# A change to a kernel

A Trainium2 kernel in raw Bass for eight cores. Each change is traced through the code before it is run; then its result is given, and at the end why.

## The inputs

The reference program's inputs, by name, type and shape, before any split over the cores:

~~~text
L0_attn_x: float32 [4, 1024, 128]
L0_attn_ln_w: float32 [128]
L0_attn_ln_b: float32 [128]
L0_attn_W_in: float32 [128, 512]
L0_attn_conv_w: float32 [256, 1, 4]
L0_attn_conv_b: float32 [256]
L0_attn_W_xproj: float32 [256, 136]
L0_attn_W_dt: float32 [8, 256]
L0_attn_b_dt: float32 [256]
L0_attn_A_log: float32 [256, 64]
L0_attn_D: float32 [256]
L0_attn_W_out: float32 [256, 128]
L0_ffn_wqkv: float32 [2, 128, 1536]
L0_ffn_q_scale: float32 [2, 64]
L0_ffn_k_scale: float32 [2, 64]
L0_ffn_wo: float32 [2, 512, 128]
L0_ffn_ln_g: float32 [2, 128]
L0_ffn_ln_b: float32 [2, 128]
L0_ffn_w1: float32 [2, 128, 682]
L0_ffn_b1: float32 [2, 682]
L0_ffn_w2: float32 [2, 341, 128]
L0_ffn_b2: float32 [2, 128]
L0_c: float32 [4, 128]
L0_wmod: float32 [128, 768]
~~~

## The kernel

This version passes the check below. Parts that the changes do not touch are left out, as marked.

~~~python
from contextlib import ExitStack
import numpy as np
import concourse.bass as bass
from concourse import mybir
F32 = mybir.dt.float32
BF16 = mybir.dt.bfloat16
ALU = mybir.AluOpType
ACT = mybir.ActivationFunctionType
AX = mybir.AxisListType.X
P = 128
BATCHES = 4
CORES = 8
# ... lines 13 to 15 left out
NC2 = L // BANK
# ... lines 17 to 22 left out
GRP = 32
NG = 2 * NS // GRP
LAYERS = 2
HEADS = 8
DH = 64
WIN = 64
PAIRS = HEADS // 2
INNER = HEADS * DH
HID = int(D * 4 * 2 / 3)
FB = 3
FROWS = [min(P, HID - P * f) for f in range(FB)]
OWN = 9 * WIN
REACH = LAYERS * (WIN + 2)
HALO = 4
LIVE = OWN + HALO
WARM = L - LIVE
OFF = L - OWN
LW = LIVE // NC2
KEPT = L - OWN
assert OWN - REACH + HALO >= KEPT and LIVE % NC2 == 0
AW = OWN + WIN
CW = AW // NC2
A0 = L - AW
NWIN = OWN // WIN
# ... lines 47 to 52 stand in the diff
TILES = BANK // P
T_BLOCKS = 4
T_PAIRS = T_BLOCKS // 2
# ... lines 56 to 72 left out
LN2 = float(np.log(2.0))
NORM_SHIFT = 20
# ... lines 75 to 82 left out
    def wait(self, k=None):
        self.eng.wait_ge(self.sem, self.k if k is None else k)
FFN_IN_ATTN = {7: [("wo", 0, 0)], 8: [("dev", 0, 0)], 9: [("var", 0, 0)], 11: [("norm", 0, 0)]}
FFN_BETWEEN = [[("ag", 0, 0), ("wo", 1, 0), ("ag", 0, 1), ("ag", 0, 2), ("dev", 1, 0), ("w2", 0, 0), ("var", 1, 0)],
# ... lines 87 to 96 stand in the diff
W2_BANKS = (3, 5)
def row_banks(ch, f, last):
    return (0, 1) if f == 1 and (ch == 0 or last) else (6, 7)
VECS = {"ln_w": 1, "ln_b": 1, "c": 1, "flag": 1, "conv_b": HALVES, "D": HALVES, "qk": 4 * LAYERS,
        "ln_g": LAYERS, "ln_b2": LAYERS, "b2": LAYERS, "b1": 2 * FB * LAYERS}
def adaln_block(nc, x, vecs, W_in, conv_w, W_xproj, W_dt, A_log, W_out, wqkv, wo, w1, w2, wmod,
                k_ident, k_centre, k_heads, k_spread, k_mask, k_tables, out):
    b_rows = nc.dram_tensor("b_rows", (NS, L), F32, kind="Internal").ap()
    c_rows = nc.dram_tensor("c_rows", (NS, UPRIGHT), F32, kind="Internal").ap()
    with ExitStack() as ctx:
        def sb(name, shape, dt=F32):
            return ctx.enter_context(nc.sbuf_tensor(name, shape, dt))
        def sem(name):
            return ctx.enter_context(nc.semaphore(name))
        ps = ctx.enter_context(nc.psum_tensor("ps", [P, 8, BANK], F32))
        def banks(first, n=NC2, rows=slice(0, P)):
            return ps[rows, first:first + n, :].rearrange("p a b -> p (a b)")
        ident = sb("ident", [P, P])
        ident16 = sb("ident16", [P, P], BF16)
        centre = sb("centre", [P, P])
        mean_col = sb("mean_col", [P, 1])
        ln_var = sb("ln_var", [P, NC2, CWIN])
        rstd = sb("rstd", [P, NC2, CWIN])
        minus_half = sb("minus_half", [P, 1])
        xT = sb("xT", [P, L])
        hres = sb("hres", [P, L])
        hf = sb("hf", [P, AW])
        lnA = sb("lnA", [P, L])
        lnB = sb("lnB", [P, L])
        fin = sb("fin", [P, AW])
        mod = sb("mod", [P, 6])
        gate = sb("gate", [P, 2])
        gtmp = sb("gtmp", [P, 2, 2])
        silu_c = sb("silu_c", [P, 1])
        vec_s = sb("vec_s", [P, sum(VECS.values())])
        at, col = {}, 0
        for name, width in VECS.items():
            at[name], col = vec_s[:, col:col + width], col + width
# ... lines 135 to 142 stand in the diff
        used = [0]
        def carve(n):
            a = arena[:, used[0]:used[0] + n]
            used[0] += n
            assert used[0] <= ARENA, used[0]
            return a
        def carve3(a, n):
            return carve(a * n).rearrange("p (a n) -> p a n", a=a)
        zs = carve3(HALVES, LIVE)
        zt = carve3(T_BLOCKS, DI)
        gated_t = carve3(T_BLOCKS, DI)
        up_C = [carve3(HALVES, UPRIGHT) for _ in range(2)]
        turned_C = [carve(2 * DI) for _ in range(TURNS)]
        xn = carve(L + TAPS - 1)
        w_in = carve(2 * DI)
        w_taps = carve3(TAPS, P)
        conv_cols = carve(TAPS)
        A = carve3(HALVES, NS)
        w_x = carve3(HALVES, RANK + 2 * NS)
# ... lines 162 to 193 left out
        first_weights = sb("first_weights", [P, 3 * INNER + 2 * INNER + PAIRS * D + 2 * HID + FB * D + 4 * AW])
# ... lines 195 to 198 left out
        weights = [layer_weights(take_first), layer_weights(carve)]
        w_qkv, w_rot, w_1 = ([w[k] for w in weights] for k in ("qkv", "rot", "1"))
        w_o = [w["o"].rearrange("p (a n) -> p a n", a=PAIRS) for w in weights]
        w_2 = [w["2"].rearrange("p (a n) -> p a n", a=FB) for w in weights]
        tables = [w["tables"].rearrange("p (a n) -> p a n", a=4) for w in weights]
        hs = carve(AW)
        fs = carve(AW)
        gbuf = carve3(FB, CW)
        abuf = carve3(FB, CW)
        qbd = carve(PAIRS * (NWIN + 1) * P).rearrange("p (a w n) -> p a w n", a=PAIRS, w=NWIN + 1)
        kT = carve3(PAIRS, AW)
        vtok = carve3(NWIN, INNER)
# ... lines 211 to 222 stand in the diff
        srec = carve3(2, PAIRS)
        fdev, fsq = lnB[:, 0:CW], lnB[:, BANK:BANK + CW]
        names = """consts_in mod_in mamba_in attn_in silu_c mod_ps mod_sb consts_ok prep_ok a_ok
            x_in ln_dev ln_sq ln_var_ps ln_eps ln_rstd ln_bc ln_kept hres_ok xn_ok xi_ps conv_ok xc_ps z_ps u_ok zs_ok
            dtr_ps dtr_ok bc_ps bc_ok b_out c_out c_in dt_ps sp_abs sp_y series_ok sp_ok du_ok up_free up_acc
# ... lines 228 to 234 stand in the diff
            vec_step act_step pool_step pool_series marks""".split()
        s = {n: sem(n) for n in names}
        b_in = [sem(f"b_in{k}") for k in range(ROWS_B)]
        norm_loads = [(centre[:], k_centre), (xT[:], x)]
        mod_loads = [(vec_s[:], vecs), (wmod_s, wmod), (ident[:], k_ident)]
# ... lines 240 to 261 left out
        def _(sp):
# ... lines 263 to 270 left out
            sp.dma_start(heads[:], k_heads).then_inc(s["consts_in"], 16)
# ... lines 272 to 290 left out
            for l in range(LAYERS):
                sp.wait_ge(s["v_ok"], ATILES * (l + 1) + 2)
                sp.dma_start(vtok[0:WIN, 1:NWIN:2, :], vtok[WIN:P, 0:NWIN - 1:2, :]).then_inc(s["v_moved"], 16)
                sp.dma_start(vtok[WIN:P, 1:NWIN:2, :], vtok[0:WIN, 2:NWIN:2, :]).then_inc(s["v_moved"], 16)
            for ch, (c0, c1) in enumerate(FCOLS):
                sp.wait_ge(s["end_ok"], ch + 1)
                sp.dma_start(out[:, c0 - WIN:c1 - WIN], xT[:, A0 + c0:A0 + c1]).then_inc(s["stored"], 16)
            sp.wait_ge(s["stored"], 16 * NC2)
        @block.tensor
        def _(pe):
# ... lines 301 to 305 left out
            def on_all_rows(bank, ch, width, tiles):
                for t in range(tiles):
                    mm = pe.matmul(ps[:, bank, t * width:(t + 1) * width],
                                   rstd[0:width, ch, t:t + 1].broadcast_to([width, P]), ident[0:width, 0:width],
# ... lines 310 to 321 left out
            def ln_roots(q):
                for ch in range(NC2):
                    pe.wait_ge(s["ln_rstd"], NC2 * q + ch + 1)
# ... lines 325 to 331 stand in the diff
            pe.wait_ge(s["silu_c"], 1)
            for j in range(6):
# ... lines 334 to 340 left out
            for ch in range(NC2):
                pe.wait_ge(s["xn_ok"], ch + 1)
                pe.matmul(ps[:, 2 + ch, :], w_in[:, P:DI], chunk(xn, ch, first=TAPS - 1), start=True, stop=True)\
                    .then_inc(s["xi_ps"], 1)
            for ch in range(NC2):
                for k in range(TAPS):
                    mm = pe.matmul(ps[:, ch, :], w_taps[:, k, :], chunk(xn, ch, first=k),
# ... lines 348 to 384 left out
            for b in range(T_BLOCKS):
                for m in range(HALVES):
                    mm = pe.matmul(ps[:, 5, b * NS:(b + 1) * NS], u[:, m, T0 + b * P:T0 + (b + 1) * P],
                                   w_x[:, m, RANK + NS:], start=(b == 0 and m == 0), stop=(m == HALVES - 1),
                                   skip_group_check=True)
# ... lines 390 to 414 left out
            def sum_pair(G, k):
                pe.wait_ge(s["ht_ok"], T_PAIRS * G + k + 1)
                pe.matmul(ps[:, k, :], ident[:], turned_C[(T_PAIRS * G + k) % TURNS], start=False, stop=False,
                          skip_group_check=True).then_inc(s["yt_acc"], 1)
            def sum_upright(G):
                pe.wait_ge(s["hc_ok"], G + 1)
                pe.wait_ge(s["dbu_ok"], min(G + 5, NS))
                pe.matmul(ps[:, UP_BANK, 0:HALVES * UPRIGHT], ident[:], up_C[G % 2].rearrange("p a n -> p (a n)"),
                          start=False, stop=False, skip_group_check=True).then_inc(s["y_up"], 1)
# ... lines 424 to 434 left out
            for k in range(T_PAIRS):
                pe.wait_ge(s["gated_t"], k + 1)
                for b in range(2):
                    for m in range(HALVES):
                        mm = pe.transpose(ps[:, 7 - 4 * k, m * DI + b * P:m * DI + (b + 1) * P],
                                          gated_t[:, 2 * k + b, m * P:(m + 1) * P], ident[:])
# ... lines 441 to 449 left out
            deviations(lambda ch: chunk(xT, ch, CW, A0), [(s["x1_ok"], ch + 1) for ch in range(NC2)])
            ln_variances(2)
            ln_roots(2)
# ... lines 453 to 459 stand in the diff
                pe.matmul(ps[:, st % 2, 0:c1 - c0], w_qkv[l][:, col:col + P], hs[:, c0:c1], start=True, stop=True)
                pe.matmul(ps[:, 2 + st % 2, 0:c1 - c0], w_rot[l][:, col:col + P], hs[:, c0:c1],
                          start=True, stop=True).then_inc(s["qk_ps"], 1)
            def values(l, t):
                n = ATILES * l + t
                pe.wait_ge(s["v_ok"], n + 1)
# ... lines 466 to 476 stand in the diff
                for w in range(max(ch * CWIN, 1), (ch + 1) * CWIN):
# ... lines 478 to 495 stand in the diff
                pe.wait_ge(s["exp_ok"], n + 1)
                if (w + 1) % CWIN in (0, 1):
                    pe.wait_ge(s["k_ok"], PAIRS * (NC2 * l + (w + 1) // CWIN + 1) + 1)
                pe.matmul(ps[:, n % 2, :], ident16[:], mask[:, min(w, 1), :], start=True, stop=False,
                          skip_group_check=True)
                for hp in range(PAIRS):
                    mm = pe.matmul(ps[:, n % 2, hp * P:(hp + 1) * P], qbd[:, hp, w + 1, :],
                                   kT[:, hp, w * WIN:(w + 2) * WIN], start=False, stop=True, skip_group_check=True)
                mm.then_inc(s["sim_ps"], 1)
            def turn(l, w):
# ... lines 506 to 508 left out
                for hp in range(PAIRS):
                    mm = pe.transpose(ps[:, 2 + n % 2, hp * P:(hp + 1) * P], pr[:, n % 2, hp * P:(hp + 1) * P], ident[:])
                mm.then_inc(s["pt_ps"], 1)
            def weigh(l, w):
# ... lines 513 to 522 left out
                mm.then_inc(s["o_ps"], 1)
            def ffn(l, what, ch, f):
                K = NC2 * l + ch
                c0, c1 = FCOLS[ch]
                width = c1 - c0
                if what == "wo":
                    pe.wait_ge(s["o_ok"], NWIN * l + c1 // WIN)
# ... lines 530 to 535 left out
                if what == "dev":
# ... lines 537 to 539 left out
                    pe.matmul(ps[:, 5, 0:width], centre[:], fs[:, c0:c1], start=True, stop=True).then_inc(s["f_dev"], 1)
                if what == "var":
                    pe.wait_ge(s["f_sq"], K + 1)
                    pe.wait_ge(s["f_kept"], K + 1)
                    variances(5, fsq, 0, WIN, width // WIN).then_inc(s["f_var"], 1)
                if what == "norm":
                    pe.wait_ge(s["f_rstd"], K + 1)
                    on_all_rows(5, ch, WIN, width // WIN).then_inc(s["f_bc"], 1)
                if what == "ag":
                    rows, o = FROWS[f], f * P
# ... lines 550 to 557 left out
                    pe.matmul(ps[0:rows, a_bank, 0:width], w_1[l][:, o:o + rows], fin[:, c0:c1], start=True, stop=True)
                    pe.matmul(ps[0:rows, g_bank, 0:width], w_1[l][:, HID + o:HID + o + rows], fin[:, c0:c1],
                              start=True, stop=True).then_inc(s["ag_ps"], 1)
                if what == "w2":
                    for k, rows in enumerate(FROWS):
                        pe.wait_ge(s["ff_ok"], FB * K + k + 1)
                        mm = pe.matmul(ps[:, W2_BANKS[ch], 0:width], w_2[l][0:rows, k, :], abuf[0:rows, k, 0:width],
                                       start=(k == 0), stop=(k == FB - 1))
                    mm.then_inc(s["w2_ps"], 1)
            pe.wait_ge(s["attn_in"], 32)
            pe.wait_ge(s["consts_in"], 16)
            pe.wait_ge(s["ident16_ok"], 1)
            for l in range(LAYERS):
                pe.wait_ge(weights_in[l], 16 * N_LOADS)
                pe.wait_ge(weights_ok[l], N_SCALED)
# ... lines 573 to 583 stand in the diff
                    for piece in FFN_IN_PROJ.get(st, ()):
                        if l:
                            ffn(l - 1, *piece)
                scores(l, 0)
                for g in range(NWIN + 3):
# ... lines 589 to 592 left out
                    for piece in FFN_IN_ATTN.get(g, ()):
# ... lines 594 to 598 left out
                    for j in LATE_INV_AT.get(g, ()):
                        inverse(l, PAIRS + j)
# ... lines 601 to 606 left out
        def _(act):
            own = Steps(act, s["act_step"])
            def ln_squares(q):
                width, tiles = LN_TILES[q]
                for ch in range(NC2):
                    act.wait_ge(s["ln_dev"], NC2 * q + ch + 1)
                    act.activation(lnB[:, ch * BANK:ch * BANK + width * tiles], ps[:, 4 + ch, 0:width * tiles],
                                   ACT.Square).then_inc(s["ln_sq"], 1)
            def ln_eps(q):
                width, tiles = LN_TILES[q]
                for ch in range(NC2):
                    act.wait_ge(s["ln_var_ps"], NC2 * q + ch + 1)
                    act.activation(ln_var[0:width, ch, 0:tiles], ps[0:width, 6 + ch, 0:tiles], ACT.Identity,
                                   bias=epsv[0:width, 0:1]).then_inc(s["ln_eps"], 1)
# ... lines 621 to 626 left out
            for m, src, ready in ((1, u[:, 1, :], (s["conv_ok"], 1)), (0, banks(0), (s["xc_ps"], NC2))):
                act.wait_ge(*ready)
                act.activation(u[:, m, :], src, ACT.Silu, bias=at["conv_b"][:, m:m + 1]).then_inc(s["u_ok"], 1)
# ... lines 630 to 634 left out
            def rows_copy(ch):
                act.wait_ge(s["bc_ps"], ch + 1)
                act.copy(bc[:, ch * BANK:(ch + 1) * BANK], ps[:, 4 + ch, :]).then_inc(s["bc_ok"], 1)
            for m in range(HALVES):
# ... lines 639 to 642 left out
                act.activation(spY[:, m, :], spY[:, m, :], ACT.Exp, scale=-1.0).then_inc(s["sp_y"], 1)
            act.wait_ge(s["sp_y"], HALVES)
            table(act, LOG)
            for m in range(HALVES):
                act.activation(spL[:, m, :], spY[:, m, :], ACT.Ln, bias=epsv[:, 1:2]).then_inc(s["sp_ok"], 1)
            act.wait_ge(s["z_ps"], 1)
            act.copy(zt.rearrange("p a n -> p (a n)"), banks(6)).then_inc(s["zs_ok"], 1)
# ... lines 650 to 653 left out
            act.copy(C_cols.rearrange("p a n -> p (a n)"), ps[:, 5, 0:T_BLOCKS * NS]).then_inc(s["ct_ok"], 1)
            def decays(G, m):
                if G:
                    act.wait_ge(s["h_ok"], HALVES * (G - 1) + m + 1)
                act.activation(decay(m), steps[:, m, :], ACT.Exp, scale=A[:, m, G:G + 1]).then_inc(s["da_ok"], 1)
            def turned_outputs(G, k):
# ... lines 660 to 664 left out
                for b in range(2):
                    o = act.activation(turned_C[n % TURNS][:, b * DI:(b + 1) * DI], bank[:, b * DI:(b + 1) * DI], ACT.Copy,
                                       scale=C_cols[:, 2 * k + b, G:G + 1])
# ... lines 668 to 690 left out
            act.copy(zs[:, :, UPRIGHT:UPRIGHT + 2 * P], ps[:, 7, :].rearrange("p (a n) -> p a n", a=HALVES))\
                .then_inc(s["gated"], 1)
            ln_squares(2)
            ln_eps(2)
# ... lines 695 to 728 stand in the diff
                act.wait_ge(s["prob_ok"], n + 1)
                for hp in range(PAIRS):
                    cols = slice(hp * P, (hp + 1) * P)
                    e = act.activation(ex[:, n % 2, cols], ps[:, n % 2, cols], ACT.Exp, bias=nmax[:, n % 2, hp:hp + 1],
                                       scale=qinv[:, w + 1, hp:hp + 1])
                e.then_inc(s["exp_ok"], 1)
            def turned(l, w):
                n = NWIN * l + w
                act.wait_ge(s["pt_ps"], n + 3)
                act.wait_ge(s["o_ps"], n + 1)
                act.copy(pT[:, n % 2, :], ps[:, 2 + n % 2, :]).then_inc(s["pt_ok"], 1)
            def ffn(l, what, ch, f):
                K = NC2 * l + ch
                width = FCOLS[ch][1] - FCOLS[ch][0]
                if what == "dev":
                    act.wait_ge(s["f_dev"], K + 1)
                    act.activation(fsq[:, 0:width], ps[:, 5, 0:width], ACT.Square).then_inc(s["f_sq"], 1)
                if what == "var":
                    act.wait_ge(s["f_var"], K + 1)
                    tiles = width // WIN
                    act.activation(ln_var[0:WIN, ch, 0:tiles], ps[0:WIN, 5, 0:tiles], ACT.Identity,
                                   bias=epsv[0:WIN, 0:1]).then_inc(s["f_eps"], 1)
                if what == "ag":
                    rows = FROWS[f]
# ... lines 753 to 755 left out
                    act.activation(gbuf[0:rows, f, 0:width], ps[0:rows, row_banks(ch, f, l == LAYERS - 1)[1], 0:width],
                                   ACT.Gelu, bias=b1s[0:rows, l, 1, f:f + 1]).then_inc(s["g_ok"], 1)
            def prepare_weights(l, part):
                if part == 0:
                    act.wait_ge(weights_in[l], 16 * N_LOADS)
                if part < 2:
                    act.copy(head_halves(w_rot[l])[:, :, part, :], head_halves(w_qkv[l])[:, :, 1 - part, :])\
                        .then_inc(weights_ok[l], 1)
                else:
                    t = part - 2
                    act.activation(tables[l][:, t, :], tables[l][:, t, :], ACT.Copy, scale=qv[:, l, t:t + 1])\
                        .then_inc(weights_ok[l], 1)
            for name in ("v_ok", "sq_ok", "exp_ok", "pt_ok"):
# ... lines 769 to 782 stand in the diff
                        if l:
# ... lines 784 to 796 stand in the diff
                        table(act, GELU)
                    for piece in FFN_IN_ATTN.get(g, ()):
# ... lines 799 to 805 left out
        def _(dve):
            own = Steps(dve, s["vec_step"])
            def ln_cols(q, ch):
                width, tiles = LN_TILES[q]
                return slice(ch * BANK, ch * BANK + width * tiles)
# ... lines 811 to 815 left out
            def ln_end(q, dst, scale, shift, inc, off=0, chunks=range(NC2)):
                width, tiles = LN_TILES[q]
                n = width * tiles
                for ch in chunks:
                    cols = ln_cols(q, ch)
# ... lines 821 to 829 left out
                    else:
                        dve.tensor_scalar(part, lnA[:, cols], scale, shift, ALU.mult, ALU.add).then_inc(s[inc], 1)
# ... lines 832 to 866 left out
            dve.tensor_copy(ident16[:], ident[:]).then_inc(s["ident16_ok"], 1)
# ... lines 868 to 883 left out
            dve.tensor_copy(dtr[0:RANK], banks(2, rows=slice(0, RANK))).then_inc(s["dtr_ok"], 1)
# ... lines 885 to 974 left out
            for ch in range(NC2):
                cols = slice(WARM + ch * LW, WARM + (ch + 1) * LW)
                dve.wait_ge(s["mix_ps"], ch + 1)
                dve.scalar_tensor_tensor(xT[:, cols], ps[:, 4 + ch, 0:LW], gate[:, 0:1], xT[:, cols],
                                         ALU.mult, ALU.add).then_inc(s["x1_ok"], 1)
            ln_keep(2)
            dve.sem_inc(s["halves_ok"], 2)
            for name in ("k_ok", "f_out", "o_ok"):
                dve.sem_inc(s[name], 1)
            dve.memset(hs[DH:P, 0:1], 0.0)
            def shift(ch):
                c0, c1 = ch * CW, (ch + 1) * CW
# ... lines 987 to 1010 stand in the diff
                if k == 1:
                    own.wait()
                    own.done(dve.tensor_tensor(t, t, y, ALU.mult))
                if k == 2:
                    own.wait()
                    own.done(dve.scalar_tensor_tensor(y, t, -3.0, y, ALU.add, ALU.mult))
# ... lines 1017 to 1037 stand in the diff
                dve.wait_ge(s["qcol_ps"], NC2 * l + ch + 1)
                w0, w1 = max(ch * CWIN, 1), (ch + 1) * CWIN
                own.done(dve.tensor_copy(qinv[:, w0:w1, :], ps[:, 4 + ch, (w0 - ch * CWIN) * PAIRS:CWIN * PAIRS]
                                         .rearrange("p (w a) -> p w a", a=PAIRS)))
            def scaled(l, f):
# ... lines 1043 to 1049 stand in the diff
                n = NWIN * l + w
                dve.wait_ge(s["sim_ps"], n + 1)
                m = nmax[:, n % 2, :]
# ... lines 1053 to 1066 left out
            def head_out(l, w):
                dve.wait_ge(s["o_ps"], NWIN * l + w + 3)
                dve.tensor_copy(oT[:, :, w * WIN:(w + 1) * WIN],
                                ps[:, 4, 0:PAIRS * WIN].rearrange("p (a i) -> p a i", i=WIN)).then_inc(s["o_ok"], 1)
            def ffn(l, what, ch, f):
                K = NC2 * l + ch
                c0, c1 = FCOLS[ch]
                width = c1 - c0
                if what == "wo":
                    dve.wait_ge(s["wo_ps"], K + 1)
                    dve.tensor_tensor(hf[:, c0:c1], hf[:, c0:c1], ps[:, WO_BANKS[ch], 0:width], ALU.add).then_inc(s["attn_ok"], 1)
# ... lines 1078 to 1080 left out
                    dve.tensor_copy(fs[DH:P, a:b], hf[DH:P, a - 1:b - 1]).then_inc(s["fs_ok"], 1)
# ... lines 1082 to 1092 left out
                if what == "ag":
                    rows = FROWS[f]
# ... lines 1095 to 1098 left out
                    dve.scalar_tensor_tensor(abuf[0:rows, f, 0:width],
                                             ps[0:rows, row_banks(ch, f, l == LAYERS - 1)[0], 0:width],
                                             b1s[0:rows, l, 0, f:f + 1], gbuf[0:rows, f, 0:width], ALU.add, ALU.mult)\
                        .then_inc(s["ff_ok"], 1)
                if what == "w2":
                    dve.wait_ge(s["w2_ps"], K + 1)
                    dve.scalar_tensor_tensor(hf[:, c0:c1], ps[:, W2_BANKS[ch], 0:width], at["b2"][:, l:l + 1], hf[:, c0:c1],
# ... lines 1106 to 1109 left out
                    else:
                        dve.scalar_tensor_tensor(xT[:, A0 + c0:A0 + c1], hf[:, c0:c1], gate[:, 1:2],
                                                 xT[:, A0 + c0:A0 + c1], ALU.mult, ALU.add).then_inc(s["end_ok"], 1)
            for ch in range(NC2):
                ln_end(2, hf, mod[:, 4:5], mod[:, 3:4], "batch_ok", off=WIN, chunks=(ch,))
                dve.wait_ge(s["batch_ok"], ch + 1)
# ... lines 1116 to 1126 stand in the diff
                    if st == QUERY_NORMS_AT + 1:
                        query_norms(l, 0)
                    for piece in FFN_IN_PROJ.get(st, ()):
                        if l:
                            ffn(l - 1, *piece)
# ... lines 1132 to 1147 stand in the diff
                        query_norms(l, 1)
                    for j in LATE_INV_AT.get(g, ()):
                        scaled(l, PAIRS + j)
                    for piece in FFN_IN_ATTN.get(g, ()):
# ... lines 1152 to 1160 left out
        def _(pool):
# ... lines 1162 to 1166 left out
                                       minus_half[0:width, 0:1].broadcast_to([width, tiles]), ALU.pow)\
                        .then_inc(s["ln_rstd"], 1)
# ... lines 1169 to 1175 stand in the diff
            pool.wait_ge(weights_in[0], 16 * N_LOADS)
            for a in range(2):
# ... lines 1178 to 1218 left out
            pool.memset(kT[:, :, 0:WIN - HALO], 0.0)
            pool.memset(qbd, 0.0).then_inc(s["qbd_ok"], 1)
            layer_norm(2)
            pool.sem_inc(s["raw_ok"], 2)
# ... lines 1223 to 1232 stand in the diff
                    q0, rows, win = FCOLS[ch][0], slice(0, DH), "p (w i) -> p w i"
                    pool.wait_ge(s["qbd_ok"], 1)
                    pool.tensor_tensor(qbd[rows, hp, q0 // WIN:c1 // WIN, 0:WIN],
                                       qcos[rows, st % 2, q0 - c0:c1 - c0].rearrange(win, i=WIN),
                                       qsin[rows, st % 2, q0 - c0:c1 - c0].rearrange(win, i=WIN), ALU.add)\
                        .then_inc(s["raw_ok"], 1)
            def probs(l, w):
                n = NWIN * l + w
                pool.wait_ge(s["rsum_ok"], n + 1)
                pool.wait_ge(s["pt_ps"], n + 1)
                pool.tensor_tensor(pr[:, n % 2, :].rearrange("p (a j) -> p a j", j=P),
                                   ex[:, n % 2, :].rearrange("p (a j) -> p a j", j=P),
                                   srec[:, n % 2, :].unsqueeze(2).broadcast_to([P, PAIRS, P]),
# ... lines 1246 to 1272 left out
def columns(v):
    return np.ascontiguousarray(v.reshape(-1, P).T)
def packed_vectors(a, batch, part):
    half = DH // 2
    qk = []
    for l in range(LAYERS):
        for name in ("L0_ffn_q_scale", "L0_ffn_k_scale"):
            v = a[name][l]
            qk += [np.tile(v, 2), np.tile(np.concatenate([v[half:], v[:half]]), 2)]
    b1 = np.zeros((LAYERS, 2, FB, P), np.float32)
    for p in range(2):
        for f, rows in enumerate(FROWS):
            b1[:, p, f, :rows] = a["L0_ffn_b1"][:, p * HID + f * P:p * HID + f * P + rows]
    named = {"ln_w": a["L0_attn_ln_w"], "ln_b": a["L0_attn_ln_b"], "c": a["L0_c"][batch],
             "flag": np.full(P, float(part > 0), np.float32), "conv_b": a["L0_attn_conv_b"],
             "D": a["L0_attn_D"], "qk": np.stack(qk), "ln_g": a["L0_ffn_ln_g"],
             "ln_b2": a["L0_ffn_ln_b"], "b2": a["L0_ffn_b2"], "b1": b1}
    return np.concatenate([columns(named[n]) for n in VECS], 1)
# ... lines 1291 to 1302 stand in the diff
    prev = np.where(j >= i, np.float32(0), no)
    usual, first = np.concatenate([prev, own], 1), np.concatenate([np.full_like(own, no), own], 1)
    mask = np.stack([np.concatenate([usual if part else first] * PAIRS, 1), np.concatenate([usual] * PAIRS, 1)], 1)
    mask = np.concatenate([mask, mask], 0).astype(np.float32)
    half = np.arange(0, DH, 2, dtype=np.float32)
    freq = np.float32(1.0) / np.float32(10000.0) ** (half / np.float32(DH))
    t = np.arange(AW, dtype=np.float32) + (part * (L - OWN) - WIN)
    angle = t[:, None] * freq[None, :]
    base = (half + np.float32(0.4 * DH)) / np.float32(1.4 * DH)
    power = (t - L // 2) / np.float32(WIN // 2)
    scale = base[None, :] ** power[:, None]
    angle, scale = (np.concatenate([a, a], 1).T for a in (angle, scale))
    sign = np.where(np.arange(DH) < DH // 2, -1.0, 1.0).astype(np.float32)[:, None]
    cos, sin = np.cos(angle), np.sin(angle) * sign
    tables = np.stack([cos * scale * 8, sin * scale * 8, cos / scale, sin / scale], 1)
    tables = np.concatenate([tables, tables], 0).astype(np.float32)
    return {"k_ident": ident, "k_centre": centre, "k_heads": heads, "k_spread": spread, "k_mask": mask,
# ... lines 1320 to 1330 left out
    for core in range(CORES):
# ... lines 1332 to 1345 left out
    for core in range(CORES):
# ... lines 1347 to 1353 left out
~~~

## The check

Each version is built for the chip and then run in the instruction-level simulator with its race detector on. The run must end, and the outputs must be finite and agree with the reference within bounds. A version can fail by a data race, a semaphore race, a deadlock, NaN or inf, wrong values, a read of memory that it has not written, or a refusal by the build. The simulator fills memory that was never written with NaN and refuses most reads of bytes that still belong to an earlier tile.

## Change 1, to the kernel above

~~~diff
--- before.py
+++ after.py
@@ -47,6 +47,7 @@
 CWIN = CW // WIN
 ATILES = AW // P
 BLOCKS = 2 * PAIRS
+SQUARES = 2 * PAIRS
 STEPS = NC2 * BLOCKS
 CCOLS = [(WIN - HALO, CW), (CW, AW)]
 FCOLS = [(WIN, CW), (CW, AW)]
@@ -87,10 +88,11 @@
                [("ag", 0, 0), ("wo", 1, 0), ("ag", 0, 1), ("dev", 1, 0), ("ag", 0, 2), ("var", 1, 0), ("w2", 0, 0)]]
 FFN_IN_PROJ = {0: [("norm", 1, 0)], 1: [("ag", 1, 0)], 3: [("ag", 1, 1)], 4: [("ag", 1, 2)], 6: [("w2", 1, 0)]}
 VALUES_AT = {8: (0, 1), 9: (2,), 10: (3,), 11: (4,)}
-ACT_NORM_AT = {8: 0, 11: 1, 12: 2}
-DVE_NORM_AT = {9: (0, 1), 10: (2, 3), 11: (4,), 12: (5,)}
+ACT_NORM_AT = 8
+DVE_NORM_AT = {9: (0, 1), 10: (2, 3)}
 QUERY_NORMS_AT = 12
-INV_AT = (13, 14, 15, 16)
+INV_AT = {12: (0, 1), 13: (2, 3)}
+SCALED_AT = {13: (0, 1), 14: (2, 3)}
 LATE_INV_AT = {1: range(0, 4)}
 PREPARE_AT = range(11, 17)
 WO_BANKS = (5, 4)
@@ -135,8 +137,8 @@
         qv = at["qk"].rearrange("p (l a) -> p l a", a=4)
         b1s = at["b1"].rearrange("p (l a f) -> p l a f", a=2, f=FB)
         epsv = sb("epsv", [P, 4])
-        heads = sb("heads", [P, BLOCKS, 3 * GRP])
-        unhead = sb("unhead", [P, BLOCKS, P], BF16)
+        heads = sb("heads", [P, 2, GRP])
+        unhead = sb("unhead", [P, P])
         mask = sb("mask", [P, 2, BANK], BF16)
         ARENA = 35700
         arena = sb("arena", [P, ARENA])
@@ -211,12 +213,11 @@
         oT = carve3(PAIRS, OWN)
         qcos = carve3(2, CW)
         qsin = carve3(2, CW)
-        qsq = carve3(2, CW)
+        qsq = carve3(SQUARES, CW)
         ex, pT, pr = (carve3(2, BANK) for _ in range(3))
         nlog = carve(CW)
         ninv = carve(CW)
         nrest = carve(CW)
-        nparts = carve(CW // 2).bitcast(BF16)
         nmax = carve3(2, PAIRS)
         qinv = carve3(NWIN + 1, PAIRS)
         ssum = carve3(2, PAIRS)
@@ -228,7 +229,7 @@
             ct_ps ct_ok dbu_ok dbp_ok tail_ok da_ok h_ok hc_ok y_acc ht_ps ht_ok yt_acc y_up silu_z gated gated_t back_ps gated_up
             mix_ps x1_ok batch_ok
             ident16_ok qbd_ok w0_in w1_in w0_ok w1_ok hs_ok v_ps v_ok v_moved qk_ps sq_ok ss_ps halves_ok raw_ok
-            norm_log norm_exp norm_min norm_hi norm_rest norm_mid norm_ok inv_ps qcol_ps q_ok k_ok
+            norm_log norm_exp norm_min inv_ps qcol_ps q_ok k_ok
             sim_ps max_ok exp_ok sum_ok rsum_ok prob_ok pt_ps pt_ok o_ps o_ok wo_ps attn_ok fs_ok
             f_dev f_sq f_kept f_var f_eps f_rstd f_bc f_norm f_in ag_ps g_ok ff_ok w2_ps f_out
             end_ok stored
@@ -325,7 +326,7 @@
                     on_all_rows(6 + ch, ch, *LN_TILES[q]).then_inc(s["ln_bc"], 1)
             def chunk(ap, ch, width=BANK, first=0):
                 return ap[:, first + ch * width:first + (ch + 1) * width]
-            for name in ("ss_ps", "pt_ps", "o_ps"):
+            for name in ("pt_ps", "o_ps"):
                 pe.sem_inc(s[name], 2)
             deviations(lambda ch: chunk(xT, ch), [(s["x_in"], 16 * len(norm_loads))] * NC2)
             ln_variances(0)
@@ -453,7 +454,7 @@
             def project(l, st):
                 ch, j = st // BLOCKS, st % BLOCKS
                 c0, c1 = CCOLS[ch]
-                col = (j % 2) * INNER + (j // 2) * P
+                col = (j // PAIRS) * INNER + (j % PAIRS) * P
                 if j == 0:
                     pe.wait_ge(s["hs_ok"], NC2 * l + ch + 1)
                 pe.wait_ge(s["halves_ok"], STEPS * l + st + 1)
@@ -466,11 +467,15 @@
                 pe.matmul(ps[:, 6 + n % 2, :], hs[:, t * P:(t + 1) * P], w_qkv[l][:, 2 * INNER:],
                           start=True, stop=True).then_inc(s["v_ps"], 1)
             def norms(l, st):
-                ch, j = st // BLOCKS, st % BLOCKS
-                pe.wait_ge(s["sq_ok"], STEPS * l + st + 3)
+                ch, kind = st // BLOCKS, st % BLOCKS // PAIRS
+                first = st - st % PAIRS
+                pe.wait_ge(s["sq_ok"], STEPS * l + first + PAIRS + 2)
                 width = CCOLS[ch][1] - CCOLS[ch][0]
-                pe.matmul(ps[0:3 * GRP, 4 + ch, 0:width], heads[:, j, :], qsq[:, st % 2, 0:width],
-                          start=(j == 0), stop=(j == BLOCKS - 1)).then_inc(s["ss_ps"], 1)
+                for hp in range(PAIRS):
+                    mm = pe.matmul(ps[hp * GRP:(hp + 1) * GRP, 4 + ch, 0:width], heads[:, kind, :],
+                                   qsq[:, (first + hp) % SQUARES, 0:width], start=(kind == 0), stop=(kind == 1),
+                                   skip_group_check=True)
+                mm.then_inc(s["ss_ps"], 1)
             def query_norms(l, ch):
                 pe.wait_ge(s["norm_min"], NC2 * l + ch + 1)
                 c0 = CCOLS[ch][0]
@@ -478,18 +483,19 @@
                     cols = slice(w * WIN - c0, (w + 1) * WIN - c0)
                     for h in range(2):
                         mm = pe.matmul(ps[h * DH:(h + 1) * DH, 4 + ch, w % CWIN * PAIRS:(w % CWIN + 1) * PAIRS],
-                                       ninv[0:2 * BLOCKS, cols], ident[0:2 * BLOCKS, h:2 * BLOCKS:4],
+                                       ninv[:, cols], ident[:, h:P:GRP],
                                        start=True, stop=True)
                 mm.then_inc(s["qcol_ps"], 1)
             def inverse(l, f):
                 ch, hp = f // PAIRS, f % PAIRS
-                pe.wait_ge(s["norm_ok"], NC2 * l + ch + 1)
+                pe.wait_ge(s["norm_min"], NC2 * l + ch + 1)
+                rows = slice(hp * GRP, (hp + 1) * GRP)
                 if f > 1:
                     pe.wait_ge(s["k_ok"], NC2 * PAIRS * l + f)
                 else:
                     pe.wait_ge(s["v_ok"], ATILES * (l + 1) + 2)
                 width = CCOLS[ch][1] - CCOLS[ch][0]
-                pe.matmul(ps[:, 6 + f % 2, 0:width], unhead[0:3 * GRP, 2 * hp + 1, :], nparts[0:3 * GRP, 0:width],
+                pe.matmul(ps[:, 6 + f % 2, 0:width], unhead[rows, :], ninv[rows, 0:width],
                           start=True, stop=True).then_inc(s["inv_ps"], 1)
             def scores(l, w):
                 n = NWIN * l + w
@@ -573,11 +579,11 @@
                 for st in range(STEPS + 1):
                     if st < STEPS:
                         project(l, st)
-                    if st in INV_AT:
-                        inverse(l, st - min(INV_AT))
+                    for f in INV_AT.get(st, ()):
+                        inverse(l, f)
                     for t in VALUES_AT.get(st, ()):
                         values(l, t)
-                    if st >= 1:
+                    if st and st % PAIRS == 0:
                         norms(l, st - 1)
                     if st == QUERY_NORMS_AT:
                         query_norms(l, 0)
@@ -695,34 +701,26 @@
             def squares(l, st):
                 n = STEPS * l + st
                 act.wait_ge(s["qk_ps"], n + 1)
-                act.wait_ge(s["ss_ps"], n + 1)
+                if n >= SQUARES:
+                    act.wait_ge(s["ss_ps"], (n - SQUARES) // PAIRS + 1)
                 width = CCOLS[st // BLOCKS][1] - CCOLS[st // BLOCKS][0]
-                act.activation(qsq[:, st % 2, 0:width], ps[:, st % 2, 0:width], ACT.Square).then_inc(s["sq_ok"], 1)
+                act.activation(qsq[:, st % SQUARES, 0:width], ps[:, st % 2, 0:width], ACT.Square).then_inc(s["sq_ok"], 1)
             def value_copy(l, t):
                 n = ATILES * l + t
                 act.wait_ge(s["v_ps"], n + 1)
                 act.copy(vtok[:, 2 * t, :], ps[:, 6 + n % 2, :]).then_inc(s["v_ok"], 1)
-            def norm_piece(l, ch, k):
+            def norm_roots(l, ch):
                 K, width = NC2 * l + ch, CCOLS[ch][1] - CCOLS[ch][0]
-                rows = slice(0, 3 * GRP)
-                if k == 0:
-                    act.wait_ge(s["ss_ps"], STEPS * l + BLOCKS * (ch + 1) + 2)
-                    if K:
-                        act.wait_ge(s["norm_ok"], K)
-                    act.activation(nlog[rows, 0:width], ps[rows, 4 + ch, 0:width], ACT.Ln, scale=float(2 ** NORM_SHIFT),
-                                   bias=epsv[rows, 2:3]).then_inc(s["norm_log"], 1)
-                    act.wait_ge(s["norm_log"], K + 1)
-                    act.activation(ninv[rows, 0:width], nlog[rows, 0:width], ACT.Exp, scale=-0.5,
-                                   bias=epsv[rows, 3:4]).then_inc(s["norm_exp"], 1)
-                if k == 1:
-                    act.wait_ge(s["norm_min"], K + 1)
-                    if ch:
-                        act.wait_ge(s["inv_ps"], PAIRS * (NC2 * l + 1))
-                    act.copy(nparts[rows, 0:width], ninv[rows, 0:width]).then_inc(s["norm_hi"], 1)
-                if k == 2:
-                    act.wait_ge(s["norm_rest"], K + 1)
-                    rows = slice(0, 2 * GRP)
-                    act.copy(nparts[rows, 0:width], nrest[rows, 0:width]).then_inc(s["norm_mid"], 1)
+                act.wait_ge(s["ss_ps"], 2 * (K + 1))
+                if K:
+                    act.wait_ge(s["norm_min"], K)
+                    act.wait_ge(s["qcol_ps"], K)
+                    act.wait_ge(s["inv_ps"], PAIRS * K)
+                act.activation(nlog[:, 0:width], ps[:, 4 + ch, 0:width], ACT.Ln, scale=float(2 ** NORM_SHIFT),
+                               bias=epsv[:, 2:3]).then_inc(s["norm_log"], 1)
+                act.wait_ge(s["norm_log"], K + 1)
+                act.activation(ninv[:, 0:width], nlog[:, 0:width], ACT.Exp, scale=-0.5,
+                               bias=epsv[:, 3:4]).then_inc(s["norm_exp"], 1)
             def exps(l, w):
                 n = NWIN * l + w
                 act.wait_ge(s["max_ok"], n + 1)
@@ -769,14 +767,14 @@
                 act.sem_inc(s[name], 2)
             for l in range(LAYERS):
                 for st in range(STEPS + 1):
-                    if st == min(ACT_NORM_AT):
+                    if st == ACT_NORM_AT:
                         table(act, LOG_EXP)
                     if st < STEPS:
                         squares(l, st)
                     for t in VALUES_AT.get(st, ()):
                         value_copy(l, t)
-                    if st in ACT_NORM_AT:
-                        norm_piece(l, 0, ACT_NORM_AT[st])
+                    if st == ACT_NORM_AT:
+                        norm_roots(l, 0)
                     if l + 1 < LAYERS and st in PREPARE_AT:
                         prepare_weights(l + 1, st - min(PREPARE_AT))
                     for piece in FFN_IN_PROJ.get(st, ()):
@@ -784,13 +782,9 @@
                             ffn(l - 1, *piece)
                 for g in range(NWIN + 3):
                     if g == 0:
-                        norm_piece(l, 1, 0)
-                    if g == 1:
-                        norm_piece(l, 1, 2)
+                        norm_roots(l, 1)
                     if g < NWIN:
                         exps(l, g)
-                    if g == 0:
-                        norm_piece(l, 1, 1)
                     if 2 <= g < NWIN + 2:
                         turned(l, g - 2)
                     if g == NWIN + 2:
@@ -987,24 +981,25 @@
                 dve.tensor_copy(hs[0:DH, c0:c1], hf[0:DH, c0:c1])
                 c0 = max(c0, 1)
                 dve.tensor_copy(hs[DH:P, c0:c1], hf[DH:P, c0 - 1:c1 - 1]).then_inc(s["hs_ok"], 1)
+            def second_heads(n):
+                return n // BLOCKS * PAIRS + min(n % BLOCKS, PAIRS) if n > 0 else 0
             def halves(l, st):
                 ch, j = st // BLOCKS, st % BLOCKS
                 n = STEPS * l + st
-                t = 2 * (j % 2)
+                t = 2 * (j // PAIRS)
                 c0, c1 = CCOLS[ch]
                 if st == 0:
                     dve.wait_ge(weights_ok[l], N_SCALED)
                 dve.wait_ge(s["sq_ok"], n + 3)
                 dve.wait_ge(s["raw_ok"], n + 1)
-                if st % 2 == 0 and n:
-                    dve.wait_ge(s["q_ok"], n // 2)
+                if second_heads(n - 1) > 0:
+                    dve.wait_ge(s["q_ok"], second_heads(n - 1))
                 dve.tensor_tensor(qcos[:, st % 2, 0:c1 - c0], ps[:, st % 2, 0:c1 - c0], tables[l][:, t, c0:c1], ALU.mult)
                 dve.tensor_tensor(qsin[:, st % 2, 0:c1 - c0], ps[:, 2 + st % 2, 0:c1 - c0], tables[l][:, t + 1, c0:c1],
                                   ALU.mult).then_inc(s["halves_ok"], 1)
             def norm_piece(l, ch, k):
                 K, width = NC2 * l + ch, CCOLS[ch][1] - CCOLS[ch][0]
-                rows = slice(0, 3 * GRP)
-                x, y, t = ps[rows, 4 + ch, 0:width], ninv[rows, 0:width], nrest[rows, 0:width]
+                x, y, t = ps[:, 4 + ch, 0:width], ninv[:, 0:width], nrest[:, 0:width]
                 if k == 0:
                     dve.wait_ge(s["norm_exp"], K + 1)
                     own.done(dve.tensor_tensor(t, x, y, ALU.mult))
@@ -1017,21 +1012,13 @@
                 if k == 3:
                     own.wait()
                     dve.tensor_scalar(y, y, -0.5, 1e12, ALU.mult, ALU.min).then_inc(s["norm_min"], 1)
-                if k == 4:
-                    dve.wait_ge(s["norm_hi"], K + 1)
-                    dve.tensor_tensor(t, y, nparts[rows, 0:width], ALU.subtract).then_inc(s["norm_rest"], 1)
-                if k == 5:
-                    third = slice(GRP, 2 * GRP)
-                    dve.wait_ge(s["norm_mid"], K + 1)
-                    dve.tensor_tensor(nparts[third, 0:width], nrest[third, 0:width], nparts[third, 0:width],
-                                      ALU.subtract).then_inc(s["norm_ok"], 1)
             def second_head(l, st):
                 ch, j = st // BLOCKS, st % BLOCKS
                 q0, (c0, c1) = FCOLS[ch][0], CCOLS[ch]
                 rows, win = slice(DH, P), "p (w i) -> p w i"
                 dve.wait_ge(s["qbd_ok"], 1)
                 dve.wait_ge(s["halves_ok"], STEPS * l + st + 3)
-                dve.tensor_tensor(qbd[rows, j // 2, q0 // WIN:c1 // WIN, WIN:],
+                dve.tensor_tensor(qbd[rows, j, q0 // WIN:c1 // WIN, WIN:],
                                   qcos[rows, st % 2, q0 - c0:c1 - c0].rearrange(win, i=WIN),
                                   qsin[rows, st % 2, q0 - c0:c1 - c0].rearrange(win, i=WIN), ALU.add).then_inc(s["q_ok"], 1)
             def query_norms(l, ch):
@@ -1043,7 +1030,7 @@
                 ch, hp = f // PAIRS, f % PAIRS
                 c0, c1 = CCOLS[ch]
                 dve.wait_ge(s["inv_ps"], NC2 * PAIRS * l + f + 1)
-                dve.wait_ge(s["raw_ok"], STEPS * l + ch * BLOCKS + 2 * hp + 4)
+                dve.wait_ge(s["raw_ok"], STEPS * l + ch * BLOCKS + PAIRS + hp + 3)
                 kk = kT[:, hp, c0:c1]
                 dve.tensor_tensor(kk, kk, ps[:, 6 + f % 2, 0:c1 - c0], ALU.mult).then_inc(s["k_ok"], 1)
             def row_max(l, w):
@@ -1116,11 +1103,11 @@
                 shift(ch)
             for l in range(LAYERS):
                 for st in range(STEPS + 1):
-                    if st in INV_AT:
-                        scaled(l, st - min(INV_AT))
+                    for f in SCALED_AT.get(st, ()):
+                        scaled(l, f)
                     if st < STEPS:
                         halves(l, st)
-                    if st % 2:
+                    if 0 < (st - 1) % BLOCKS + 1 <= PAIRS and st:
                         second_head(l, st - 1)
                     for k in DVE_NORM_AT.get(st, ()):
                         norm_piece(l, 0, k)
@@ -1132,16 +1119,12 @@
                 for g in range(NWIN + 3):
                     if g == 0:
                         row_max(l, 0)
-                    if g == 1:
-                        norm_piece(l, 1, 4)
                     if 1 <= g <= NWIN:
                         row_sum(l, g - 1)
                         row_rec(l, g - 1)
                     if g == 0:
                         for k in range(4):
                             norm_piece(l, 1, k)
-                    if g == 1:
-                        norm_piece(l, 1, 5)
                     if g + 1 < NWIN:
                         row_max(l, g + 1)
                     if g == min(LATE_INV_AT):
@@ -1169,7 +1152,7 @@
             pool.memset(minus_half[:], -0.5).then_inc(s["pool_step"], 1)
             pool.wait_ge(s["pool_step"], 1)
             pool.wait_ge(s["mod_in"], 16 * len(mod_loads))
-            pool.dma_start(unhead[0:3 * GRP], k_spread).then_inc(s["attn_in"], 16)
+            pool.dma_start(unhead[:], k_spread).then_inc(s["attn_in"], 16)
             pool.dma_start(mask[:], k_mask).then_inc(s["attn_in"], 16)
             for q in range(2):
                 layer_norm(q)
@@ -1223,10 +1206,10 @@
             pool.sem_inc(s["prob_ok"], 2)
             def raw(l, st):
                 ch, j = st // BLOCKS, st % BLOCKS
-                hp, n = j // 2, STEPS * l + st
+                hp, n = j % PAIRS, STEPS * l + st
                 c0, c1 = CCOLS[ch]
                 pool.wait_ge(s["halves_ok"], n + 3)
-                if j % 2:
+                if j >= PAIRS:
                     pool.tensor_tensor(kT[:, hp, c0:c1], qcos[:, st % 2, 0:c1 - c0], qsin[:, st % 2, 0:c1 - c0], ALU.add)\
                         .then_inc(s["raw_ok"], 1)
                 else:
@@ -1291,12 +1274,12 @@
 def constants(part):
     ident = np.eye(P, dtype=np.float32)
     centre = ident - np.float32(1.0 / P)
-    heads = np.zeros((P, BLOCKS, 3 * GRP), np.float32)
-    for j in range(BLOCKS):
-        for h in range(2):
-            for r in range(3):
-                heads[h * DH:(h + 1) * DH, j, r * GRP + 2 * j + h] = 1.0
-    spread = np.ascontiguousarray(heads.transpose(2, 1, 0))
+    heads = np.zeros((P, 2, GRP), np.float32)
+    spread = np.zeros((P, P), np.float32)
+    for h in range(2):
+        for kind in range(2):
+            heads[h * DH:(h + 1) * DH, kind, 2 * kind + h] = 1.0
+        spread[2 + h::GRP, h * DH:(h + 1) * DH] = 1.0
     no = np.float32(-1.0e30)
     i, j = np.arange(WIN)[:, None], np.arange(WIN)[None, :]
     own = np.where(j <= i, np.float32(0), no)
~~~

### Trace

**Step 1, the diff in order.**
- Constants: `SQUARES` = 8; `ACT_NORM_AT`, `DVE_NORM_AT`, `INV_AT` and `SCALED_AT` set the norm and inverse places.
- `heads` becomes [128,2,32], `unhead` fp32 [128,128]; `qsq` has 8 slots; `nparts` goes.
- Semaphores `norm_hi`, `norm_rest`, `norm_mid` and `norm_ok` go; `ss_ps` loses its head start of 2.
- PE: `project` takes four q pairs then four k pairs; `norms` runs once per four steps into four quadrants of bank 4+ch; `query_norms` and `inverse` read fp32 `ninv`.
- ACT: `squares` waits on grouped `ss_ps`; `norm_roots` replaces the pieces.
- DVE: `halves`, `second_head`, `scaled` and the norm pieces are re-indexed.
- Pool: `unhead[:]` load and `raw` are re-indexed. Host: `heads` and `spread` are rebuilt.

**Step 2, numbers.** WIN 64, OWN 576, AW 640, CW 320, CWIN 5, NWIN 9, PAIRS 4, BLOCKS 8, STEPS 16, ATILES 5. CCOLS = (60,320),(320,640), so the widths are 260 and 320.

**Step 3, arena.** `qsq` grows from 640 to 2560 columns and `nparts` frees 160. The attention list is: layer-1 weights 6698, hs and fs 1280, gbuf and abuf 1920, qbd 5120, kT 2560, vtok 4608, oT 2304, qcos and qsin 1280, qsq 2560, ex/pT/pr 3072, nlog/ninv/nrest 960, small ones 64. That is 32426 columns against 35700. Whether carving restarts at 0 is in left-out lines, so the total cannot be fully formed. The moved buffers are first written after `hs_ok`, which follows the mix.

**Step 4, does the new q/k order agree everywhere?** `col = (j // PAIRS) * INNER + (j % PAIRS) * P`: j=0 gives 0, j=3 gives 384, j=4 gives 512, j=7 gives 896. `halves` has t=0 for j<4 and t=2 above, matching cos/sin for q and k. `raw` writes kT for j≥4 with hp=j%4, otherwise qbd. `second_head` runs at st=1..4 and 9..12 for steps 0..3 and 8..11; st=0 gives (-1)%8+1=8 and st=16 gives 8, both excluded. It writes `qbd[rows, j,...]`, j=0..3. All consumers agree.

**Step 5, can `qcos`/`qsin` slots be overwritten early?** Halves n reuses the slot of n-2. `raw_ok >= n+1`, head start 2, means raws 0..n-2 are done. `second_heads(n-1)`: n=2 gives 1 (step 0), n=6 gives 4, n=10 gives second_heads(9)=5 (step 8), n=18 gives second_heads(17)=9 (step 16). DVE issued each of those one iteration earlier, so the self-wait is satisfiable. Both readers are covered.

**Step 6, `qsq` and `ss_ps`.** Squares n writes slot n%8, last used by n-8. The wait is `(n - SQUARES) // PAIRS + 1`: n=8 needs 1, n=12 needs 2, n=16 needs 3, n=20 needs 4. Norms run at PE st=4,8,12,16 with first=0,4,8,12. They wait `sq_ok >= 16l+first+6`; with head start 2 that is squares through first+3. So n=8 needs PE st 4, which needs squares 3: no cycle. n=16 needs layer 0's st 12. The lost head start matches the new counts.

**Step 7, PSUM accumulation.** The four matmuls write partitions 0, 32, 64 and 96 on, each with start for kind 0 and accumulation for kind 1. The Trainium skill (PSUM) states that `first_mm` clears the bank only over the quadrants written, so hp=1's start does not clear hp=0. Between st 4 and st 8 nothing shown starts in bank 4: FFN pieces at 4 and 6 use banks 6/7 and 5. For ch=1, bank 5 opens at st 12, after the w2 read at DVE st 6; `query_norms(l, 0)` at st 12 uses bank 4. Row hp*32+2*kind+h holds each sum; the other rows are zeros, so all 128 rows are written before ACT reads them.

**Step 8, `norm_roots`.** `ss_ps >= 2*(K+1)`: K=0 needs 2 (PE st 8), K=1 needs 4 (st 16), K=2 needs 6. `ninv` is overwritten only after `norm_min >= K`, `qcol_ps >= K` and `inv_ps >= 4K`. K=1 needs inverses 0..3, PE st 12 and 13; K=2 needs eight, finished in layer 0's attention. Zero rows become Ln of the bias, then 1.5y capped at 1e12: finite. Rows 96..127 of `epsv` are newly read in columns 2 and 3; their fill is left out. The DVE pieces at st 9 and 10 keep their `own.wait()` chain, and `x` is read only in k=0.

**Step 9, inverse and scaled.** PE st 12: project 12, then inverses 0 and 1 wait `norm_min >= 1` (DVE st 10) and `v_ok >= 7` (ACT st 11). Norms 11 needs squares 11 only. PE st 13: inverse 2 waits `k_ok >= 2`, that is scaled 0 with head start 1; DVE issues scaled 0 and 1 at st 13 before halves 13. Inverse 3 waits scaled 1. Scaled 2 and 3 come at st 14 with `inv_ps` 4. No cycle. Scaled 0 waits `raw_ok >= 7`, five raws, so step 4 wrote kT pair 0; ch=1, hp=3 needs 18, sixteen raws.

**Step 10, is there a row-tile collision?** Inverses hp=0 and hp=2 use different 32-row tiles into bank 6, and the skill's PSUM page warns that software must keep such tiles apart. Inverse f+2 waits for scaled f, which waits for inverse f. Neighbours 0 and 1 use banks 6 and 7. That hazard is closed by `pe.wait_ge(s["k_ok"], NC2 * PAIRS * l + f)`.

**Step 11, operand values and legality.** `spread[2 + h::GRP, h*DH:...]` is one on rows 2+h of each quadrant: the k rows. `ident[:, h:P:GRP]` picks columns h, 32+h, 64+h, 96+h, four values into a PAIRS-wide output: the q rows. Both inverse operands are fp32 on the same rows. The skill (TensorE) allows tile positions 0/32/64/96 for row and column, so hp=3 at 96 is legal. `k_spread` is [128,128] and fills `unhead` without a cast; `attn_in` 32 still counts two loads.

**Step 12, late half and scores.** ACT g=0 runs `norm_roots(l,1)` before exps 0; its needs are all earlier PE work. DVE g=0 does row_max 0 then the pieces; `scores(l,0)` needs `k_ok >= 5`, scaled 3 at DVE st 14. Inverses 4..7 wait `norm_min >= 2`; f=4 needs `k_ok >= 4`, scaled 2. Scaled 3 waits `raw_ok >= 10`, so ch 0's q raws are in qbd; w=4 needs `k_ok >= 9`, which needs all sixteen raws. No printed line waits on a removed semaphore.

**Step 13, weighing.** No fault was found. The riskiest new access is the rewrite of `ninv` that PE still reads, closed by `act.wait_ge(s["inv_ps"], PAIRS * K)` beside the `qcol_ps` wait. What remains is the hidden arena start, the `epsv` fill and builder rules at partition 96. The forecast is a pass.

Verdict before the run: it passes the check (chance of passing: 77 in 100).

### Result

The version failed with a data race.

~~~text
PsumBankConflict: PSUM bank conflict (core 0): PE WRITE(ps) and the earlier DVE READ(ps) both use PSUM bank 0, partitions 0-31, and nothing orders them: the earlier instruction is DVE instruction #451 and engine PE is only synchronized with DVE instructions through #450.
Prior Instruction I-5148 : DVE TensorTensor wait:S[q_ok]>=8 out=[dt.float32@arena_set+24490:[[35700, 128], [1, 320]]] in=[dt.float32@ps_set:[[4096, 128], [1, 320]], dt.float32@first_weights_set+5738:[[6698, 128], [1, 320]]] op=AluOpType.mult 
Current Instruction I-1766 :  PE Matmult wait:S[k_ok]>=5 out=[dt.float32@ps_set:[[4096, 128], [1, 512]]] in=[dt.bfloat16@mask_set:[[1024, 128], [1, 512]], dt.bfloat16@ident16_set:[[128, 128], [1, 128]]] start_tensor_calc=True stop_tensor_calc=False tile_size=(128, 128) tile_position=(0, 0) 
~~~

## Trying a fix

DVE #451 waits `q_ok` >= 8, reads bank 0, 320 wide: `halves(0, 14)`, since `second_heads(13)` is 4 + 4. The PE write is the mask matmul of `scores(0, 0)`; its `k_ok` >= 5 counts the head start and scaled 0 to 3. `SCALED_AT` now places scaled 3 at step 14, before `halves(0, 14)`, which matches #450 and #451. The old `INV_AT` had scaled 3 at step 16, behind all halves. PE's last `halves_ok` wait, in project 15, is 16: head start 2 and halves 0 to 13. Halves 14 and 15 still read banks 0/2 and 1/3, which `scores` and `turn` overwrite. Missing is a wait for `STEPS * (l + 1) + 2`. Before `scores(l, 0)` it covers all four banks in both layers and leaves `SCALED_AT` alone.

~~~diff
--- before.py
+++ after.py
@@ -591,4 +591,5 @@
                         if l:
                             ffn(l - 1, *piece)
+                pe.wait_ge(s["halves_ok"], STEPS * (l + 1) + 2)
                 scores(l, 0)
                 for g in range(NWIN + 3):
~~~

The counts are 18 and 34, reached exactly by halves 15 of each layer, so every DVE read of banks 0 to 3 precedes the attention writes. Halves 15 needs squares 15, raws 0 to 13 and eight second heads, none behind `scores`, so no cycle arises. Squares 14 and 15 are already covered by the last `norms`. A second fault later in attention or layer 1, or wrong values, remains the main risk. Chance of passing: 85 in 100.

The patched version passed the check.

The run confirms that the added order suffices for the simulator; the patched version was not run on a chip. It cures the fault. In layer 0, `scores(0, 0)` also waits for `halves(0, 15)`, which its bank 0 write does not need, so that overlap is given up. "every DVE read of banks 0 to 3" is too wide: `row_max` reads banks 0 and 1 after the scores. No printed line shows another place to mend.

## Why change 1 failed

A semaphore wait orders only what was issued up to the increment that it counts. Raw Bass adds no wait of its own here, and one PSUM bank and quadrant needs order between two engines even where the data do not depend on each other. Before the change, the `k_ok` wait in `scores` gave that order by position alone, since the first four `scaled` calls ended behind the last `halves`.

`halves_ok` rises on the second multiply, so its last count in a layer also covers banks 2 and 3.

The result on a chip could be wrong: the Trainium skill's PSUM page says hardware does not arbitrate TensorE and VectorE in one bank and quadrant, and colliding reads return wrong data (not run).

The trace in hindsight. Step 12 went wrong. It says "`scores(l,0)` needs `k_ok >= 5`, scaled 3 at DVE st 14" and checks only that the wait can be met. It never asked what the matmul overwrites, or whether the wait still came after that bank's last reader. Step 9 had already recorded that scaled 2 and 3 come at step 14, but did not follow what DVE still has to issue there.

The printed loop shows it: `scaled(l, f)` stands before `halves(l, st)`. The `norms` call at PE step 16 waits only on ACT's `sq_ok`, so it orders the squares and not DVE. Step 13's "No fault was found" falls with this.

Step 12's "its needs are all earlier PE work" also leaves out `act.wait_ge(s["norm_min"], K)`, a count that DVE raises at step 10; nothing turns on it here. Step 5's "one iteration earlier" does not fit n=6: the second head of step 3 is issued at step 4, two iterations before `halves(l, 6)`; its wait can still be met. Step 3's sizes up to `oT` add to 24490, exactly the offset in the message, which bears out that carving restarted at 0.

To carry over. When a change moves a semaphore increment earlier in an engine's stream, list every wait on it and check which accesses it used to cover by position, such as the last reads of a PSUM bank that the waiter overwrites.
